# A change to a kernel

A Trainium2 kernel in raw Bass. Each change is traced through the code before it is run; then its result is given, and at the end why.

## The inputs

From the reference program:

~~~python
kernel_name = 'mk_gnn_resnorm_d1_gnn_r32_950bf6'
~~~

The reference program's inputs, by name, type and shape:

~~~text
x: float32 [50000, 128]
src: int32 [50000]
dst: int32 [50000]
edge_attr_3: float32 [50000, 3]
edge_weight: float32 [50000]
L0_gnn_W_up0: float32 [32, 32]
L0_gnn_W_up1: float32 [32, 32]
L0_gnn_mlp_w0: float32 [8, 64]
L0_gnn_mlp_b0: float32 [64]
L0_gnn_mlp_w1: float32 [64, 64]
L0_gnn_mlp_b1: float32 [64]
L0_gnn_mlp_w2: float32 [64, 128]
L0_gnn_mlp_b2: float32 [128]
L0_gnn_W_out0: float32 [64, 32]
L0_gnn_W_out1: float32 [64, 32]
~~~

## The kernel

This version passes the check below. Parts that the changes do not touch are left out, as marked.

~~~python
from contextlib import ExitStack
import concourse.bass as bass
from concourse import mybir
from concourse.alu_op_type import AluOpType as ALU
F32 = mybir.dt.float32
I32 = mybir.dt.int32
ACT = mybir.ActivationFunctionType
AX_X = mybir.AxisListType.X
P = 128
N = 50000
E = 50000
D = 128
MUL = 32
NB = 8
HID = 64
AVG = 16.0
EPS = 1e-5
G = 4
ROWE = G * P
UNITS = -(-E // ROWE)
FULL = E // ROWE
TILES = UNITS * G
PAIRS = UNITS // 2
LAG = 6
RING = 4
SRING = 8
STATS_AFTER = 4
NORM_AFTER = STATS_AFTER + 1
RATE = 3 / 4
FAR = 100.0
DENSE_FROM = 4
SPARE = (G + 1) * P
MIDW = 9 * MUL
ROWS = 13
CHUNK = P * ROWS
CHUNKS = N // CHUNK
REST = N - CHUNKS * CHUNK
PIECE = 625
PIECES = N // PIECE
PIECES_FIRST = 2
ROUNDS = 3
SSTEPS = 5 + 3 * ROUNDS
RSQRT_BITS = float(0x5f3759df)
assert UNITS % 2 == 0 and LAG <= SRING and (UNITS - 2) % SRING == 0 and UNITS <= P and FULL == UNITS - 1 and FULL >= 96
assert NORM_AFTER > STATS_AFTER and NORM_AFTER > RING // 2 and (UNITS - 2) % RING == 0 and CHUNKS % 2 == 0 and PIECES % 2 == 0 and N % PIECE == 0 and REST <= P
def bass_gnn(nc, x, src, dst, edge_vec, edge_len, W_up0, W_up1, w0, b0, w1, b1, w2, b2, W_out0, W_out1, out):
    acc = nc.dram_tensor("acc", (N + SPARE, D), F32, kind="Internal").ap()
    ctx = ExitStack()
    with ctx:
        def sb(name, shape, dt=F32):
            return ctx.enter_context(nc.sbuf_tensor(name, shape, dt))
        def psum(name, shape):
            return ctx.enter_context(nc.psum_tensor(name, shape, F32))
        def sem(name):
            return ctx.enter_context(nc.semaphore(name))
        ident = sb("ident", [P, P])
        backward = sb("backward", [P, P])
        earlier = sb("earlier", [P, P])
        dump_row = sb("dump_row", [P, G], I32)
        dump_rowf = sb("dump_rowf", [P, G])
        zeros = sb("zeros", [P, SPARE // P, D])
# ... lines 62 to 74 left out
        src_raw = sb("src_raw", [UNITS, G, P], I32)
        dst_raw = sb("dst_raw", [UNITS, G, P], I32)
        src_rawf = sb("src_rawf", [UNITS, G, P])
        dst_rawf = sb("dst_rawf", [UNITS, G, P])
# ... lines 79 to 85 left out
        meet_too = sb("meet_too", [1, 2, TILES])
        piece_int = sb("piece_int", [1, UNITS], I32)
        pieces = sb("pieces", [1, UNITS])
        meet_unit = sb("meet_unit", [1, UNITS])
        by_index = sb("by_index", [1, PAIRS])
        scatter_orders = sb("scatter_orders", [1, UNITS], I32)
        least = [sb(f"least{k}", [1, 2 * P]) for k in range(2)]
        final_int = sb("final_int", [1, PAIRS], I32)
        rising = sb("rising", [1, PAIRS])
        final = sb("final", [1, 1 + PAIRS])
        fresh = sb("fresh", [1, PAIRS])
        half_chunk = sb("half_chunk", [1, PAIRS])
        dense_orders = sb("dense_orders", [1, NORM_AFTER + PAIRS], I32)
        done_count = sb("done_count", [1, 3], I32)
        dst_all = sb("dst_all", [P, UNITS, G])
        gap_all = sb("gap_all", [P, UNITS, G])
        index = sb("index", [P, UNITS, 2, G], I32)
        vec_all = sb("vec_all", [P, TILES, 3])
        vec_sq = sb("vec_sq", [P, TILES, 3])
        norm = sb("norm", [P, TILES])
        len_all = sb("len_all", [P, TILES])
        beyond = sb("beyond", [P, TILES])
        len_clip = sb("len_clip", [P, TILES])
        basis_all = sb("basis_all", [P, TILES, NB])
# ... lines 110 to 126 left out
        total = sb("total", [P, 4, ROWS, D])
        normed = sb("normed", [P, 2, ROWS, D])
        stats = sb("stats", [P, ROWS, 6])
        mean = sb("mean", [P, ROWS])
        half_gap = sb("half_gap", [P, ROWS])
        gap_sq = sb("gap_sq", [P, ROWS])
        var = sb("var", [P, ROWS])
        bits = sb("bits", [P, ROWS], I32)
        rstd = sb("rstd", [P, 2, ROWS])
        shift = sb("shift", [P, 2, ROWS])
# ... lines 137 to 196 left out
        total_in = [sem(f"total_in{b}") for b in range(2)]
# ... lines 198 to 201 left out
        stored = [sem(f"stored{b}") for b in range(2)]
        block = ctx.enter_context(nc.Block())
        WEIGHT_DMAS = 1 + 3 + G + 2 + 2 + 4 + 1 + 4
# ... lines 205 to 219 left out
        def column(v):
            return v.rearrange("(k a) -> k a", a=1)
        def wide(a, axis, n):
            a = a.unsqueeze(axis)
            shape = list(a.shape)
            shape[axis] = n
            return a.broadcast_to(shape)
        def turns(a, w):
            return a.rearrange("p (j w) (r q) -> p w q j r", w=2, r=2)[:, w]
        def row_tiles(a, w):
            return a[:, w:w + 3:2, 0:UNITS].rearrange("p q (j r) -> p q j r", r=2)
        @block.sync
        def _(sp):
            load_edges(sp, [(dst_raw, dst, 1), (vec_raw, edge_vec, 3)])
            sp.wait_ge(zeroed, 1)
            sp.dma_start(acc[N:N + SPARE, :].rearrange("(p k) d -> p k d", p=P), zeros[:, :, :]).then_inc(spare_rows, 16)
            def copy(h, b, waits=True):
                if waits:
                    sp.wait_ge(acc_init[b], 16 * h)
                    sp.sem_inc(sp_passed, 1)
                rows = bass.ds(N - PIECE - (2 * h + b) * PIECE, PIECE)
                to, of = (a[rows, :].rearrange("n d -> (n d)").rearrange("(p f) -> p f", p=P) for a in (acc, x))
                sp.dma_start(to, of).then_inc(acc_init[b], 16)
            for k in range(PIECES_FIRST):
                copy(k // 2, k % 2, waits=k >= 2)
            sp.wait_ge(consts, 1)
            sp.dma_start(up_raw[0:MUL, 0:MUL], W_up0).then_inc(loaded, 16)
            for c in range(3):
                rows = up_raw[MUL + c:MUL + c + 3 * (MUL - 1) + 1:3, MUL * (c + 1):MUL * (c + 2)]
                sp.dma_start(rows, W_up1).then_inc(loaded, 16)
            for i in range(G):
                sp.dma_start(mlp0_raw[NB * i:NB * (i + 1), i // 2, HID * (i % 2):HID * (i % 2 + 1)], w0
                             ).then_inc(loaded, 16)
            for s in range(2):
                half = slice(HID * s, HID * (s + 1))
                sp.dma_start(mlp1[half, half], w1).then_inc(loaded, 16)
                sp.dma_start(mlp2[half, s, :], w2).then_inc(loaded, 16)
                sp.dma_start(bias0[half, :], column(b0)).then_inc(loaded, 16)
                sp.dma_start(bias1[half, :], column(b1)).then_inc(loaded, 16)
            sp.dma_start(bias2[:, :], b2.partition_broadcast(P)).then_inc(loaded, 16)
            for h in range(2):
                for k in range(2):
                    w = W_out0 if h == 0 and k == 0 else W_out1
                    sp.dma_start(out_raw[2 * MUL * k:2 * MUL * (k + 1), h, MUL * k:MUL * (k + 1)], w
                                 ).then_inc(loaded, 16)
            with sp.Fori(PIECES_FIRST // 2, PIECES // 2) as h:
                for b in range(2):
                    copy(h, b)
            for b in range(2):
                sp.wait_ge(acc_init[b], 16 * (PIECES // 2))
            sp.wait_ge(tables, 1)
            def load(h, b):
                c = 2 * h + b
                sp.wait_ge(stats_ready, c + 1)
                sp.wait_ge(normed_ready, c + 1)
                sp.dma_start(total[:, bass.ds(2 * (h % 2) + b, 1), :, :].rearrange("p b r d -> p (b r d)"),
                             acc[bass.ds(N - CHUNK - c * CHUNK, CHUNK), :].rearrange("(p r) d -> p (r d)", p=P)
                             ).then_inc(total_in[b], 16)
            def landed(j):
                for i in range(G):
                    sp.wait_ge(slot_done[1][i], 16 * j + 32)
            def store(h, b):
                c = 2 * h + b
                sp.wait_ge(normed_ready, c + 5)
                sp.sem_inc(sp_passed, 1)
                sp.dma_start(out[bass.ds(N - CHUNK - c * CHUNK, CHUNK), :].rearrange("(p r) d -> p (r d)", p=P),
                             normed[:, b, :, :].rearrange("p r d -> p (r d)")).then_inc(stored[b], 16)
            def orders_of(at):
                order = sp.value_load(dense_orders[0:1, bass.ds(at, 1)], min_val=0, max_val=2 * CHUNKS - 2)
                return [(order // 4, b, (order // 2 if b else order) % 2) for b in range(2)]
            def pair(j, stores=True):
                if stores:
                    for h, b, now in orders_of(j + 1):
                        with sp.If(now):
                            store(h, b)
                for h, b, now in orders_of(j + NORM_AFTER):
                    with sp.If(now):
                        landed(j)
                        load(h, b)
            with sp.Fori(0, PAIRS - 1) as j:
                pair(j)
            pair(PAIRS - 1, stores=False)
            landed(PAIRS - 1)
            done = sp.value_load(done_count[0:1, 0:1], min_val=0, max_val=CHUNKS - 1)
            with sp.If(done % 2):
                load(done // 2, 1)
            with sp.If(CHUNKS - 1 - done):
                with sp.Fori((done + 1) // 2, CHUNKS // 2) as h:
                    for b in range(2):
                        load(h, b)
            sp.wait_ge(stats_ready, CHUNKS + 1)
            sp.wait_ge(normed_ready, CHUNKS + 1)
            sp.dma_start(total[0:REST, CHUNKS % 4, 0, :], acc[0:REST, :]).then_inc(total_in[0], 16)
            for b in range(2):
                sp.wait_ge(stored[b], 16 * (CHUNKS // 2 + 2 - b))
        @block.gpsimd
        def _(pool):
            pool.memset(src_raw[96:UNITS, :, :], 0).then_inc(cleared, 1)
            pool.iota(dst_raw[96:UNITS, :, :], [[0, G], [1, P]], base=N + G * P, channel_multiplier=0).then_inc(cleared, 1)
            pool.memset(len_raw[96:UNITS, :, :], 0.0).then_inc(cleared, 1)
            pool.memset(vec_raw[96:UNITS, :, :, :], 0.0).then_inc(cleared, 1)
            pool.wait_ge(cleared, 4)
# ... lines 322 to 325 left out
            for k in range(NB):
                pool.memset(minus_k[:, k:k + 1], float(-k))
            pool.memset(ident[:, :], 0.0)
            pool.memset(backward[:, :], 0.0)
            pool.iota(by_index[:, :], [[1, PAIRS]], base=0, channel_multiplier=0,
                      allow_small_or_imprecise_dtypes=True)
            pool.memset(final[:, :], 0.0)
            pool.memset(dense_orders[:, :], 0)
            pool.memset(meet[:, :, :], 0.0)
            for a in least:
                pool.memset(a[:, :], float(N))
            pool.memset(earlier[:, :], 1.0).then_inc(consts, 1)
            pool.wait_ge(consts, 2)
# ... lines 339 to 344 left out
            def landed(n):
                return slot_done[n // G % 2][n % G], 16 * (n // G // 2) + 32
            def here(u, i):
                return (slot_done[u][i], 16) if u < 2 else (gathered[u % 2][i], 16 * (u // 2))
            def gathers(u):
                if u >= SRING:
                    pool.wait_ge(senderT_ps, u - SRING + 1)
                for i in range(G):
                    if u >= 1:
                        pool.wait_ge(*here(u - 1, i))
                    pool.indirect_dma_start(sender[:, u % SRING, i, :], None, x,
                                            bass.IndirectOffsetOnAxis(ap=index[:, u, 0, i:i + 1], axis=0)
                                            ).then_inc(here(u, i)[0], 16)
            def scatters(v):
# ... lines 359 to 364 left out
                for i in range(G):
# ... lines 366 to 368 left out
                    for of in (n - 2, n - 1) if i == 0 else (n - 1,):
                        if of >= 0:
                            to, count_after = landed(of)
                            pool.wait_ge(to, count_after - 16 + 16 * meets)
                    pool.sem_inc(pool_passed, 1)
                    pool.indirect_dma_start(acc, bass.IndirectOffsetOnAxis(ap=index[:, v, 1, i:i + 1], axis=0),
# ... lines 375 to 386 left out
        def _(pe):
# ... lines 388 to 428 left out
            def hidden0(u, k):
                b = k % 2
                pe.wait_ge(basisT_ready, u + 1)
                for q in range(2):
                    mm = pe.matmul(ps_hid[:, q, :], mlp0[:, q, :], basisT[:, b, :], start=True, stop=True)
                mm.then_inc(hid0_ps, 1)
            def hidden1(u, k):
                pe.wait_ge(hid0_ready, u + 1)
                pe.matmul(ps_hid[:, 2:4, :], mlp1[:, :], hid0[:, k % 2, :], start=True, stop=True
                          ).then_inc(hid1_ps, 1)
            def project_up(u, k):
                b = k % 2
                pe.wait_ge(senderT_ready, u + 1)
                if k >= 1:
                    pe.wait_ge(up_used, u)
                for i in range(G):
                    mm = pe.matmul(ps_up[:, i, :], senderT[:, b, P * i:P * (i + 1)], up[:, :], start=True, stop=True)
                mm.then_inc(up_ps, 1)
            def radial(u, k):
                b = k % 2
                pe.wait_ge(hid1_ready, u + 1)
                for i in range(G):
                    mm = pe.matmul(ps_wts[:, i, :], hid1[:, b, P * (i // 2):P * (i // 2 + 1)], mlp2[:, i % 2, :],
                                   start=True, stop=True)
                mm.then_inc(wts_ps, 1)
            def sums(v, k, r):
                b = k % 2
                if r == 0:
                    pe.wait_ge(mid_ready, v + 1)
                if k >= 1:
                    pe.wait_ge(sum_ready[r], v)
                for i in range(2):
                    for h in range(2):
                        mm = pe.matmul(ps_sum[r][:, i, h, :], mid[:, b, 2 * r + i, P * h:P * (h + 1)],
                                       same[:, b, 2 * r + i, :], start=True, stop=True)
                mm.then_inc(sum_ps[r], 1)
            def project_out(v, k):
                b = k % 2
                if k >= 1:
                    pe.wait_ge(msg_ready, v)
                for i in range(G):
                    if i % 2 == 0:
                        pe.wait_ge(sum_ready[i // 2], v + 1)
                    for h in range(2):
                        mm = pe.matmul(ps_msg[:, i, 2 * MUL * h:2 * MUL * (h + 1)], sumT[:, b, i, h, :],
                                       outw[:, h, :], start=True, stop=True)
                mm.then_inc(msg_ps, 1)
            def unit(u, k, following=True, tail=False):
                if not tail:
                    hidden0(u, k)
                    project_up(u, k)
                if k >= 1:
                    sums(u - 1, k - 1, 0)
                if not tail:
                    hidden1(u, k)
                if k >= 1:
                    sums(u - 1, k - 1, 1)
                if not tail:
                    radial(u, k)
                if following and not tail:
                    turn(u + 1, k + 1)
                if k >= 1:
                    project_out(u - 1, k - 1)
# ... lines 492 to 501 left out
        def _(act):
            load_edges(act, [(src_raw, src, 1), (len_raw, edge_len, 1)])
            for b in range(2):
                act.dma_start(start[:, b:b + 1], column(b0)).then_inc(stored[b], 16)
            len_units = len_all[:, :].rearrange("p (v i) -> p v i", i=G)
            vec_units = vec_all[:, :, :].rearrange("p (v i) c -> p v i c", i=G)
# ... lines 508 to 517 left out
            act.wait_ge(act_pre, 1)
            act.activation(basis_all[:, :, :], basis_all[:, :, :], ACT.Exp, scale=-0.5).then_inc(act_pre, 1)
            act.wait_ge(dve_pre, 5)
            act.activation(norm[:, :], norm[:, :], ACT.Sqrt).then_inc(act_pre, 1)
# ... lines 522 to 531 left out
            def stage(u, k):
                b = k % 2
                act.copy(basis[:, b, :].rearrange("p (i k) -> p i k", k=NB), basis_all[:, bass.ds(u * G, G), :])
                act.copy(dst_now[:, b, :], dst_all[:, bass.ds(u, 1), :].rearrange("p v i -> p (v i)")
                         ).then_inc(basis_staged, 1)
            def sums_out(v, k, r):
                b = k % 2
                act.wait_ge(sum_ps[r], v + 1)
                act.copy(sumT[:, b, 2 * r:2 * r + 2, :, :], ps_sum[r][:, :, :, :]).then_inc(sum_ready[r], 1)
            def msg_out(v, k):
                b = k % 2
                act.wait_ge(msg_ps, v + 1)
                slot = bass.ds(v % RING, 1)
                if k >= RING:
                    for i in range(G):
                        act.wait_ge(slot_done[b][i], 8 * (v - b) - 8 * RING + 32)
                act.copy(msg[:, slot, :, 0:MUL].rearrange("p s i k -> p (s i) k"), ps_msg[:, :, 0:MUL])
                act.copy(msg[:, slot, :, MUL:D].rearrange("p s i (k c) -> p (s i) c k", c=3),
                         ps_msg[:, :, MUL:D].rearrange("p i (c k) -> p i c k", c=3)).then_inc(msg_ready, 1)
            def turned(u, k, stage_next=True):
                b = k % 2
                act.wait_ge(basisT_ps, u + 1)
                act.copy(basisT[:, b, :], ps_hid[0:G * NB, 2, :]).then_inc(basisT_ready, 1)
                act.wait_ge(senderT_ps, u + 1)
                act.copy(senderT[:, b, :], ps_sT[:, :]).then_inc(senderT_ready, 1)
                if stage_next:
                    stage(u + 2, k)
            def silu0(u, k):
                act.wait_ge(hid0_ps, u + 1)
                act.activation(hid0[:, k % 2, :], ps_hid[:, 0:2, :].rearrange("p q e -> p (q e)"), ACT.Silu,
                               bias=bias0[:, :]).then_inc(hid0_ready, 1)
            def unit(u, k, tail=False, meanwhile=None):
                b = k % 2
                if not tail:
                    silu0(u, k)
                if k >= 1:
                    sums_out(u - 1, k - 1, 0)
                if not tail:
                    act.wait_ge(hid1_ps, u + 1)
                    act.activation(hid1[:, b, :], ps_hid[:, 2:4, :].rearrange("p q e -> p (q e)"), ACT.Silu,
                                   bias=bias1[:, :]).then_inc(hid1_ready, 1)
                if k >= 1:
                    sums_out(u - 1, k - 1, 1)
                if meanwhile is not None:
                    meanwhile()
                if not tail and not (isinstance(u, int) and u + 1 >= UNITS):
                    turned(u + 1, k + 1, stage_next=not isinstance(u, int) or u + 3 < UNITS)
                if k >= 1:
                    msg_out(u - 1, k - 1)
            act.wait_ge(prepared, 4)
            act.wait_ge(act_pre, 2)
            act.sem_inc(stats_ready, 2)
            act.sem_inc(normed_ready, 4)
            def normalise(h, b, part, rows=ROWS, parts=P, store=False):
                c = 2 * h + b
                if part == 0:
                    act.wait_ge(shift_ready, c + 1)
                    act.wait_ge(stored[b], 16 * h + 16)
                quarter = bass.ds(2 * (h % 2) + b, 1)
                half = (rows + 1) // 2
                for r in (range(half, rows) if part else range(half)):
                    mm = act.activation(normed[0:parts, b, r, :],
                                        total[0:parts, quarter, r, :].rearrange("p b d -> p (b d)"), ACT.Identity,
                                        scale=rstd[0:parts, b, r:r + 1], bias=shift[0:parts, b, r:r + 1])
                if part == 0 and rows > 1:
                    return
                mm.then_inc(normed_ready, 1)
                if not store:
                    return
                act.wait_ge(normed_ready, c + 5)
                if parts == P:
                    to = out[bass.ds(N - CHUNK - c * CHUNK, CHUNK), :].rearrange("(p r) d -> p (r d)", p=P)
                    act.dma_start(to, normed[:, b, :, :].rearrange("p r d -> p (r d)")).then_inc(stored[b], 16)
                else:
                    act.dma_start(out[0:parts, :], normed[0:parts, b, 0, :]).then_inc(stored[b], 16)
            def pair(j, k):
                order = act.value_load(dense_orders[0:1, bass.ds(j, 1)], min_val=0, max_val=2 * CHUNKS - 2)
                for part in range(2):
                    def dense():
                        for b in range(2):
                            with act.If((order // 2 if b else order) % 2):
                                normalise(order // 4, b, part)
                    unit(2 * j + part, k + part, meanwhile=dense)
            stage(0, 0)
            stage(1, 1)
            turned(0, 0)
            first = RING // 2 + 1
            for u in range(2 * first):
                unit(u, u)
            act.wait_ge(tables, 1)
            with act.Fori(first, PAIRS - 2) as j:
                pair(j, 2 * first)
            for j in range(PAIRS - 2, PAIRS):
                pair(j, 2 * j)
            unit(UNITS, UNITS, tail=True)
            done = act.value_load(done_count[0:1, 2:3], min_val=0, max_val=CHUNKS - 1)
            with act.If(done % 2):
                for part in range(2):
                    normalise(done // 2, 1, part, store=True)
            with act.If(CHUNKS - 1 - done):
                with act.Fori((done + 1) // 2, CHUNKS // 2) as h:
                    for b in range(2):
                        for part in range(2):
                            normalise(h, b, part, store=True)
            normalise(CHUNKS // 2, 0, 0, 1, REST, store=True)
        @block.vector
        def _(dve):
            dve.memset(zeros[:, :, :], 0.0).then_inc(zeroed, 1)
            dve.wait_ge(edges_in, 16 * 12)
            dve.tensor_copy(src_rawf[:, :, :], src_raw[:, :, :])
            dve.tensor_copy(dst_rawf[:, :, :], dst_raw[:, :, :]).then_inc(edges_f32, 1)
            dve.wait_ge(edges_f32, 1)
            dve.tensor_reduce(low_raw[:, :], dst_rawf[:, :, :], AX_X, ALU.min).then_inc(tile_ends, 1)
            dve.tensor_reduce(high_raw[:, :], dst_rawf[:, :, :], AX_X, ALU.max).then_inc(tile_ends, 1)
            dve.wait_ge(planes, 1)
# ... lines 647 to 653 left out
            for w in range(2):
                dve.tensor_scalar(turns(low[:, :, :], w), row_tiles(ps_high[0:1, :, :], w), -1.0, float(N - 1),
                                  ALU.mult, ALU.add)
                mm = dve.tensor_scalar(turns(high[:, :, :], w), row_tiles(ps_low[0:1, :, :], w), -1.0, float(N - 1),
                                       ALU.mult, ALU.add)
            mm.then_inc(prepared, 1)
            dve.wait_ge(act_planes, 4)
# ... lines 661 to 665 left out
            dve.wait_ge(act_planes, 4)
            dve.tensor_scalar(len_clip[:, :], len_all[:, :], 0.0, 1.0, ALU.max, ALU.min).then_inc(dve_pre, 1)
            dve.tensor_scalar(beyond[:, :], len_all[:, :], 1.0, FAR, ALU.is_gt, ALU.mult).then_inc(dve_pre, 1)
            dve.wait_ge(dve_pre, 2)
            dve.tensor_tensor(len_clip[:, :], len_clip[:, :], beyond[:, :], ALU.add).then_inc(dve_pre, 1)
            dve.tensor_tensor(vec_sq[:, :, :], vec_all[:, :, :], vec_all[:, :, :], ALU.mult).then_inc(dve_pre, 1)
            dve.wait_ge(dve_pre, 4)
            dve.tensor_reduce(norm[:, :], vec_sq[:, :, :], AX_X, ALU.add).then_inc(dve_pre, 1)
            def directions():
                dve.wait_ge(act_pre, 3)
                dve.tensor_scalar(norm[:, :], norm[:, :], 1e-12, None, ALU.add).then_inc(dve_pre, 1)
                dve.wait_ge(dve_pre, 6)
                dve.reciprocal(norm[:, :], norm[:, :]).then_inc(dve_pre, 1)
                dve.wait_ge(dve_pre, 7)
                dve.tensor_tensor(vec_all[:, :, :], vec_all[:, :, :], wide(norm[:, :], 2, 3), ALU.mult
                                  ).then_inc(directions_ready, 1)
                dve.wait_ge(directions_ready, 1)
            steps = [0]
            def link(ins):
                steps[0] += 1
                ins.then_inc(table_step, 1)
                dve.wait_ge(table_step, steps[0])
            def make_scatter_orders():
                lo, hi = (a[:, :, :].rearrange("p v i -> p (v i)") for a in (low, high))
                for apart in range(1, 3):
                    n = TILES - apart
                    dve.tensor_tensor(meet[:, apart - 1, apart:TILES], hi[:, 0:n], lo[:, apart:TILES], ALU.is_ge)
                    mm = dve.tensor_tensor(meet_too[:, apart - 1, apart:TILES], hi[:, apart:TILES], lo[:, 0:n], ALU.is_ge)
                link(mm)
                for apart in range(1, 3):
                    mm = dve.tensor_tensor(meet[:, apart - 1, apart:TILES], meet[:, apart - 1, apart:TILES],
                                           meet_too[:, apart - 1, apart:TILES], ALU.mult)
                link(mm)
                link(dve.tensor_tensor(meet[:, 0, :], meet[:, 0, :], meet[:, 1, :], ALU.max))
                link(dve.tensor_reduce(meet_unit[:, :], meet[:, 0, :].rearrange("p (v i) -> p v i", i=G), AX_X, ALU.max))
                link(dve.tensor_reduce(pieces[:, :], high[:, :, :], AX_X, ALU.max))
                link(dve.tensor_scalar(piece_int[:, :], pieces[:, :], -(PIECE - 1) / 2, 1.0 / PIECE, ALU.add, ALU.mult))
                link(dve.tensor_copy(pieces[:, :], piece_int[:, :]))
                link(dve.tensor_scalar(pieces[:, :], pieces[:, :], 1.0, float(PIECES - 1), ALU.max, ALU.min))
                dve.scalar_tensor_tensor(out=scatter_orders[:, :], in0=pieces[:, :], scalar=2.0, in1=meet_unit[:, :],
                                         op0=ALU.mult, op1=ALU.add).then_inc(scatter_tables, 1)
            def make_dense_orders():
                link(dve.tensor_reduce(least[0][:, 0:UNITS], low[:, :, :], AX_X, ALU.min))
                link(dve.tensor_copy(least[1][:, 0:UNITS], least[0][:, 1:UNITS + 1]))
                now, reach = 1, 1
                link(dve.tensor_scalar(least[0][:, 0:UNITS], least[1][:, 0:UNITS], float(N), None, ALU.min))
                now = 0
                while reach < UNITS:
                    link(dve.tensor_tensor(least[1 - now][:, 0:UNITS], least[now][:, 0:UNITS],
                                           least[now][:, reach:UNITS + reach], ALU.min))
                    now, reach = 1 - now, 2 * reach
                by_pair = least[now][:, 0:UNITS].rearrange("p (j b) -> p j b", b=2)[:, :, 1]
                link(dve.tensor_scalar(final_int[:, :], by_pair, -(CHUNK - 1) / 2, 1.0 / CHUNK, ALU.add, ALU.mult))
                link(dve.tensor_copy(rising[:, :], final_int[:, :]))
                link(dve.tensor_scalar(rising[:, :], rising[:, :], float(CHUNKS - 1), None, ALU.min))
                link(dve.memset(rising[:, 0:DENSE_FROM], 0.0))
                link(dve.scalar_tensor_tensor(out=least[0][:, P:P + PAIRS], in0=by_index[:, :], scalar=-RATE,
                                              in1=rising[:, :], op0=ALU.mult, op1=ALU.add))
                now, reach = 0, 1
                while reach < PAIRS:
                    link(dve.tensor_tensor(least[1 - now][:, P:P + PAIRS], least[now][:, P:P + PAIRS],
                                           least[now][:, P - reach:P + PAIRS - reach], ALU.min))
                    now, reach = 1 - now, 2 * reach
                link(dve.scalar_tensor_tensor(out=least[now][:, P:P + PAIRS], in0=by_index[:, :], scalar=RATE,
                                              in1=least[now][:, P:P + PAIRS], op0=ALU.mult, op1=ALU.add))
                link(dve.tensor_scalar(final_int[:, :], least[now][:, P:P + PAIRS], -0.4, None, ALU.add))
                link(dve.tensor_copy(final[:, 1:1 + PAIRS], final_int[:, :]))
                for k, after in enumerate((0, STATS_AFTER, NORM_AFTER)):
                    dve.tensor_copy(done_count[:, k:k + 1], final[:, PAIRS - after:PAIRS - after + 1])
                link(dve.tensor_tensor(fresh[:, :], final[:, 1:1 + PAIRS], final[:, 0:PAIRS], ALU.subtract))
                link(dve.tensor_scalar(rising[:, :], final[:, 1:1 + PAIRS], -1.0, 0.0, ALU.add, ALU.max))
                link(dve.tensor_scalar(final_int[:, :], rising[:, :], -0.5, 0.5, ALU.add, ALU.mult))
                link(dve.tensor_copy(half_chunk[:, :], final_int[:, :]))
                link(dve.scalar_tensor_tensor(out=rising[:, :], in0=half_chunk[:, :], scalar=-2.0, in1=rising[:, :],
                                              op0=ALU.mult, op1=ALU.add))
                link(dve.scalar_tensor_tensor(out=fresh[:, :], in0=rising[:, :], scalar=1.0, in1=fresh[:, :],
                                              op0=ALU.add, op1=ALU.mult))
                dve.scalar_tensor_tensor(out=dense_orders[:, NORM_AFTER:NORM_AFTER + PAIRS], in0=half_chunk[:, :],
                                         scalar=4.0, in1=fresh[:, :], op0=ALU.mult, op1=ALU.add).then_inc(tables, 1)
                dve.wait_ge(tables, 1)
            make_scatter_orders()
            dve.wait_ge(loaded, 16 * WEIGHT_DMAS)
            def equal_receivers(u, k):
                b = k % 2
                dst_col = dst_all[:, bass.ds(u, 1), :].rearrange("p v i -> p (v i)")
                dve.wait_ge(dst_ps, u + 1)
                if k >= 2:
                    dve.wait_ge(sum_ps[1], u - 1)
                dve.tensor_tensor(same[:, b, :, :], ps_dst[:, :, :], wide(dst_col, 2, P), ALU.is_equal
                                  ).then_inc(same_ready, 1)
                dve.wait_ge(same_ready, u + 1)
                for i in range(G):
                    mm = dve.tensor_tensor_reduce(junk[:, b, i, :], same[:, b, i, :], earlier[:, :], 1.0, 0.0,
                                                  ALU.mult, ALU.add, count[:, b, i:i + 1])
                mm.then_inc(counted, 1)
            def receiver_rows(u, k, step):
                b = k % 2
                if step == 0:
                    dve.wait_ge(counted, u + 1)
                    dve.scalar_tensor_tensor(out=rowf[:, b, :], in0=count[:, b, :], scalar=1.0,
                                             in1=gap_all[:, bass.ds(u, 1), :].rearrange("p v i -> p (v i)"),
                                             op0=ALU.min, op1=ALU.mult).then_inc(rowf_ready, 1)
                else:
                    dve.wait_ge(rowf_ready, u + 1)
                    dve.tensor_tensor(index[:, bass.ds(u, 1), 1, :].rearrange("p s i -> p (s i)"),
                                      rowf[:, b, :], dst_all[:, bass.ds(u, 1), :].rearrange("p v i -> p (v i)"),
                                      ALU.add).then_inc(rows_ready, 1)
            def products(u, k):
                b = k % 2
                y = vec_all[:, bass.ds(u * G, G), :]
                w, md = wts[:, b, :, :], mid[:, b, :, :]
                s, v = ps_up[:, :, 0:MUL], ps_up[:, :, MUL:D].rearrange("p i (c k) -> p i c k", c=3)
                pairs = md[:, :, 0:8 * MUL].rearrange("p i (c k) -> p i c k", c=4)
                pj = proj[:, b, :, :].rearrange("p i (c k) -> p i c k", c=3)
                dve.wait_ge(up_ps, u + 1)
                dve.tensor_tensor(pj, v, wide(y, 3, MUL), ALU.mult).then_inc(dve_step, 1)
                receiver_rows(u, k, 0)
                dve.wait_ge(dve_step, 2 * u + 1)
                dve.tensor_reduce(dot[:, b, :, :], pj.rearrange("p i c k -> p i k c"), AX_X, ALU.add
                                  ).then_inc(dve_step_dot, 1)
                receiver_rows(u, k, 1)
                dve.wait_ge(wts_ps, u + 1)
                dve.tensor_tensor(w, ps_wts[:, :, :], wide(bias2[:, :], 1, G), ALU.add).then_inc(wts_ready, 1)
                dve.wait_ge(wts_ready, u + 1)
                dve.tensor_tensor(md[:, :, 8 * MUL:9 * MUL], w[:, :, MUL:2 * MUL], s, ALU.mult
                                  ).then_inc(dve_step, 1)
                dve.tensor_tensor(md[:, :, 0:MUL], w[:, :, 0:MUL], s, ALU.mult)
                dve.tensor_tensor(pairs[:, :, 1:4, MUL:2 * MUL], v, wide(w[:, :, 2 * MUL:3 * MUL], 2, 3), ALU.mult
                                  ).then_inc(up_used, 1)
                dve.wait_ge(dve_step, 2 * u + 2)
                dve.tensor_tensor(pairs[:, :, 1:4, 0:MUL], wide(md[:, :, 8 * MUL:9 * MUL], 2, 3), wide(y, 3, MUL),
                                  ALU.mult)
                dve.wait_ge(dve_step_dot, u + 1)
                dve.tensor_tensor(md[:, :, MUL:2 * MUL], w[:, :, 3 * MUL:D], dot[:, b, :, :], ALU.mult
                                  ).then_inc(mid_ready, 1)
            def unit(u, k, following=True):
                products(u, k)
                if following:
                    equal_receivers(u + 1, k + 1)
            def moments(h, b, rows=ROWS, parts=P):
                c = 2 * h + b
                quarter = bass.ds(2 * (h % 2) + b, 1)
                dve.wait_ge(total_in[b], 16 * h + 16)
                for r in range(rows):
                    mm = dve.bn_stats(stats[0:parts, r, :], total[0:parts, quarter, r, :].rearrange("p b d -> p (b d)"))
                mm.then_inc(stats_ready, 1)
            def statistics(h, b, rows=ROWS, parts=P):
                c = 2 * h + b
                st = stats[0:parts, 0:rows, :]
                mn, hg, gs = (a[0:parts, 0:rows] for a in (mean, half_gap, gap_sq))
                vr, rs, sh, bt = (a for a in (var[0:parts, 0:rows], rstd[0:parts, b, 0:rows],
                                              shift[0:parts, b, 0:rows], bits[0:parts, 0:rows]))
                step = SSTEPS * c
                dve.wait_ge(stats_ready, c + 3)
                dve.tensor_tensor(mn, st[:, :, 1], st[:, :, 4], ALU.add)
                dve.tensor_tensor(vr, st[:, :, 2], st[:, :, 5], ALU.add)
                dve.tensor_tensor(hg, st[:, :, 1], st[:, :, 4], ALU.subtract).then_inc(stat_step, 1)
                dve.wait_ge(stat_step, step + 1)
                dve.scalar_tensor_tensor(out=gs, in0=hg, scalar=0.25, in1=hg, op0=ALU.mult, op1=ALU.mult)
                dve.tensor_scalar(vr, vr, 1.0 / D, EPS, ALU.mult, ALU.add).then_inc(stat_step, 1)
                dve.wait_ge(stat_step, step + 2)
                dve.tensor_tensor(vr, vr, gs, ALU.add).then_inc(stat_step, 1)
                dve.wait_ge(stat_step, step + 3)
                dve.tensor_scalar(bt, vr.bitcast(I32), 1, None, ALU.logical_shift_right).then_inc(stat_step, 1)
                dve.wait_ge(stat_step, step + 4)
                dve.wait_ge(normed_ready, c + 3)
                dve.tensor_scalar(rs.bitcast(I32), bt, -1.0, RSQRT_BITS, ALU.mult, ALU.add).then_inc(stat_step, 1)
                for k in range(ROUNDS):
                    dve.wait_ge(stat_step, step + 5 + 3 * k)
                    dve.tensor_tensor(gs, rs, rs, ALU.mult).then_inc(stat_step, 1)
                    dve.wait_ge(stat_step, step + 6 + 3 * k)
                    dve.scalar_tensor_tensor(out=gs, in0=gs, scalar=-0.5, in1=vr, op0=ALU.mult, op1=ALU.mult
                                             ).then_inc(stat_step, 1)
                    dve.wait_ge(stat_step, step + 7 + 3 * k)
                    dve.scalar_tensor_tensor(out=rs, in0=gs, scalar=1.5, in1=rs, op0=ALU.add, op1=ALU.mult
                                             ).then_inc(stat_step, 1)
                dve.wait_ge(stat_step, step + SSTEPS)
                dve.scalar_tensor_tensor(out=sh, in0=mn, scalar=-0.5, in1=rs, op0=ALU.mult, op1=ALU.mult
                                         ).then_inc(shift_ready, 1)
            def pair(j, k, last=False):
                order = dve.value_load(dense_orders[0:1, bass.ds(j + NORM_AFTER - STATS_AFTER, 1)], min_val=0,
                                       max_val=2 * CHUNKS - 2)
                for part in range(2):
                    unit(2 * j + part, k + part, following=part == 0 or not last)
                    for b in range(2):
                        with dve.If((order // 2 if b else order) % 2):
                            (statistics if part else moments)(order // 4, b)
            directions()
            equal_receivers(0, 0)
            unit(0, 0)
            unit(1, 1)
            make_dense_orders()
            with dve.Fori(1, PAIRS - 1) as j:
                pair(j, 4)
            pair(PAIRS - 1, UNITS - 2, last=True)
            done = dve.value_load(done_count[0:1, 1:2], min_val=0, max_val=CHUNKS - 1)
            with dve.If(done % 2):
                moments(done // 2, 1)
                statistics(done // 2, 1)
            with dve.If(CHUNKS - 1 - done):
                with dve.Fori((done + 1) // 2, CHUNKS // 2) as h:
                    for b in range(2):
                        moments(h, b)
                        statistics(h, b)
            moments(CHUNKS // 2, 0, 1, REST)
            statistics(CHUNKS // 2, 0, 1, REST)
_INS = ['x', 'src', 'dst', 'edge_attr_3', 'edge_weight', 'L0_gnn_W_up0', 'L0_gnn_W_up1', 'L0_gnn_mlp_w0',
        'L0_gnn_mlp_b0', 'L0_gnn_mlp_w1', 'L0_gnn_mlp_b1', 'L0_gnn_mlp_w2', 'L0_gnn_mlp_b2', 'L0_gnn_W_out0',
        'L0_gnn_W_out1']
def kernel(**inputs):
    import numpy as _np
    import concourse.bacc as _bacc
    from concourse import mybir as _mybir
    from concourse.bass_utils import run_bass_kernel_spmd as _run
    nc = _bacc.Bacc("TRN2", target_bir_lowering=False, num_devices=1)
    arrays, args = {}, []
    for name in _INS:
        a = _np.ascontiguousarray(inputs[name])
        arrays[f"in_{name}_dram"] = a
        args.append(nc.dram_tensor(f"in_{name}_dram", a.shape, _mybir.dt.from_np(a.dtype), kind="ExternalInput").ap())
    args.append(nc.dram_tensor("out_0_dram", (N, D), F32, kind="ExternalOutput").ap())
# ... lines 887 to 890 left out
~~~

## The check

Each version is built for the chip and then run in the instruction-level simulator with its race detector on. The run must end, and the outputs must be finite and agree with the reference within bounds. A version can fail by a data race, a semaphore race, a deadlock, NaN or inf, wrong values, a read of memory that it has not written, or a refusal by the build. The simulator fills memory that was never written with NaN and refuses most reads of bytes that still belong to an earlier tile.

## Change 1, to the kernel above

~~~diff
--- before.py
+++ after.py
@@ -33,8 +33,10 @@
 MIDW = 9 * MUL
 ROWS = 13
 CHUNK = P * ROWS
-CHUNKS = N // CHUNK
-REST = N - CHUNKS * CHUNK
+STEP = CHUNK - 6
+CHUNKS = 30
+REST_ROWS = 2
+REST = P * REST_ROWS
 PIECE = 625
 PIECES = N // PIECE
 PIECES_FIRST = 2
@@ -42,7 +44,7 @@
 SSTEPS = 5 + 3 * ROUNDS
 RSQRT_BITS = float(0x5f3759df)
 assert UNITS % 2 == 0 and LAG <= SRING and (UNITS - 2) % SRING == 0 and UNITS <= P and FULL == UNITS - 1 and FULL >= 96
-assert NORM_AFTER > STATS_AFTER and NORM_AFTER > RING // 2 and (UNITS - 2) % RING == 0 and CHUNKS % 2 == 0 and PIECES % 2 == 0 and N % PIECE == 0 and REST <= P
+assert NORM_AFTER > STATS_AFTER and NORM_AFTER > RING // 2 and (UNITS - 2) % RING == 0 and CHUNKS % 2 == 0 and PIECES % 2 == 0 and N % PIECE == 0 and N - CHUNK - (CHUNKS - 1) * STEP in range(REST + 1)
 def bass_gnn(nc, x, src, dst, edge_vec, edge_len, W_up0, W_up1, w0, b0, w1, b1, w2, b2, W_out0, W_out1, out):
     acc = nc.dram_tensor("acc", (N + SPARE, D), F32, kind="Internal").ap()
     ctx = ExitStack()
@@ -97,6 +99,8 @@
         half_chunk = sb("half_chunk", [1, PAIRS])
         dense_orders = sb("dense_orders", [1, NORM_AFTER + PAIRS], I32)
         done_count = sb("done_count", [1, 3], I32)
+        done_odd = sb("done_odd", [1, 3])
+        done_half = sb("done_half", [1, 3], I32)
         dst_all = sb("dst_all", [P, UNITS, G])
         gap_all = sb("gap_all", [P, UNITS, G])
         index = sb("index", [P, UNITS, 2, G], I32)
@@ -273,7 +277,7 @@
                 sp.wait_ge(stats_ready, c + 1)
                 sp.wait_ge(normed_ready, c + 1)
                 sp.dma_start(total[:, bass.ds(2 * (h % 2) + b, 1), :, :].rearrange("p b r d -> p (b r d)"),
-                             acc[bass.ds(N - CHUNK - c * CHUNK, CHUNK), :].rearrange("(p r) d -> p (r d)", p=P)
+                             acc[bass.ds(N - CHUNK - c * STEP, CHUNK), :].rearrange("(p r) d -> p (r d)", p=P)
                              ).then_inc(total_in[b], 16)
             def landed(j):
                 for i in range(G):
@@ -282,7 +286,7 @@
                 c = 2 * h + b
                 sp.wait_ge(normed_ready, c + 5)
                 sp.sem_inc(sp_passed, 1)
-                sp.dma_start(out[bass.ds(N - CHUNK - c * CHUNK, CHUNK), :].rearrange("(p r) d -> p (r d)", p=P),
+                sp.dma_start(out[bass.ds(N - CHUNK - c * STEP, CHUNK), :].rearrange("(p r) d -> p (r d)", p=P),
                              normed[:, b, :, :].rearrange("p r d -> p (r d)")).then_inc(stored[b], 16)
             def orders_of(at):
                 order = sp.value_load(dense_orders[0:1, bass.ds(at, 1)], min_val=0, max_val=2 * CHUNKS - 2)
@@ -300,16 +304,18 @@
                 pair(j)
             pair(PAIRS - 1, stores=False)
             landed(PAIRS - 1)
-            done = sp.value_load(done_count[0:1, 0:1], min_val=0, max_val=CHUNKS - 1)
+            done = sp.value_load(done_count[0:1, 0:1], min_val=0, max_val=CHUNKS)
+            half = sp.value_load(done_half[0:1, 0:1], min_val=0, max_val=CHUNKS // 2 - 1)
             with sp.If(done % 2):
-                load(done // 2, 1)
-            with sp.If(CHUNKS - 1 - done):
+                load(half, 1)
+            with sp.If(CHUNKS // 2 - (done + 1) // 2):
                 with sp.Fori((done + 1) // 2, CHUNKS // 2) as h:
                     for b in range(2):
                         load(h, b)
             sp.wait_ge(stats_ready, CHUNKS + 1)
             sp.wait_ge(normed_ready, CHUNKS + 1)
-            sp.dma_start(total[0:REST, CHUNKS % 4, 0, :], acc[0:REST, :]).then_inc(total_in[0], 16)
+            sp.dma_start(total[:, CHUNKS % 4, 0:REST_ROWS, :].rearrange("p r d -> p (r d)"),
+                         acc[0:REST, :].rearrange("(p r) d -> p (r d)", p=P)).then_inc(total_in[0], 16)
             for b in range(2):
                 sp.wait_ge(stored[b], 16 * (CHUNKS // 2 + 2 - b))
         @block.gpsimd
@@ -582,7 +588,7 @@
             act.wait_ge(act_pre, 2)
             act.sem_inc(stats_ready, 2)
             act.sem_inc(normed_ready, 4)
-            def normalise(h, b, part, rows=ROWS, parts=P, store=False):
+            def normalise(h, b, part, rows=ROWS, store=False):
                 c = 2 * h + b
                 if part == 0:
                     act.wait_ge(shift_ready, c + 1)
@@ -590,20 +596,18 @@
                 quarter = bass.ds(2 * (h % 2) + b, 1)
                 half = (rows + 1) // 2
                 for r in (range(half, rows) if part else range(half)):
-                    mm = act.activation(normed[0:parts, b, r, :],
-                                        total[0:parts, quarter, r, :].rearrange("p b d -> p (b d)"), ACT.Identity,
-                                        scale=rstd[0:parts, b, r:r + 1], bias=shift[0:parts, b, r:r + 1])
-                if part == 0 and rows > 1:
+                    mm = act.activation(normed[:, b, r, :],
+                                        total[:, quarter, r, :].rearrange("p b d -> p (b d)"), ACT.Identity,
+                                        scale=rstd[:, b, r:r + 1], bias=shift[:, b, r:r + 1])
+                if part == 0:
                     return
                 mm.then_inc(normed_ready, 1)
                 if not store:
                     return
                 act.wait_ge(normed_ready, c + 5)
-                if parts == P:
-                    to = out[bass.ds(N - CHUNK - c * CHUNK, CHUNK), :].rearrange("(p r) d -> p (r d)", p=P)
-                    act.dma_start(to, normed[:, b, :, :].rearrange("p r d -> p (r d)")).then_inc(stored[b], 16)
-                else:
-                    act.dma_start(out[0:parts, :], normed[0:parts, b, 0, :]).then_inc(stored[b], 16)
+                to = out[bass.ds(N - CHUNK - c * STEP, CHUNK) if rows == ROWS else slice(0, REST), :]
+                act.dma_start(to.rearrange("(p r) d -> p (r d)", p=P),
+                              normed[:, b, 0:rows, :].rearrange("p r d -> p (r d)")).then_inc(stored[b], 16)
             def pair(j, k):
                 order = act.value_load(dense_orders[0:1, bass.ds(j, 1)], min_val=0, max_val=2 * CHUNKS - 2)
                 for part in range(2):
@@ -624,16 +628,18 @@
             for j in range(PAIRS - 2, PAIRS):
                 pair(j, 2 * j)
             unit(UNITS, UNITS, tail=True)
-            done = act.value_load(done_count[0:1, 2:3], min_val=0, max_val=CHUNKS - 1)
+            done = act.value_load(done_count[0:1, 2:3], min_val=0, max_val=CHUNKS)
+            half = act.value_load(done_half[0:1, 2:3], min_val=0, max_val=CHUNKS // 2 - 1)
             with act.If(done % 2):
                 for part in range(2):
-                    normalise(done // 2, 1, part, store=True)
-            with act.If(CHUNKS - 1 - done):
+                    normalise(half, 1, part, store=True)
+            with act.If(CHUNKS // 2 - (done + 1) // 2):
                 with act.Fori((done + 1) // 2, CHUNKS // 2) as h:
                     for b in range(2):
                         for part in range(2):
                             normalise(h, b, part, store=True)
-            normalise(CHUNKS // 2, 0, 0, 1, REST, store=True)
+            for part in range(2):
+                normalise(CHUNKS // 2, 0, part, REST_ROWS, store=True)
         @block.vector
         def _(dve):
             dve.memset(zeros[:, :, :], 0.0).then_inc(zeroed, 1)
@@ -715,9 +721,9 @@
                                            least[now][:, reach:UNITS + reach], ALU.min))
                     now, reach = 1 - now, 2 * reach
                 by_pair = least[now][:, 0:UNITS].rearrange("p (j b) -> p j b", b=2)[:, :, 1]
-                link(dve.tensor_scalar(final_int[:, :], by_pair, -(CHUNK - 1) / 2, 1.0 / CHUNK, ALU.add, ALU.mult))
+                link(dve.tensor_scalar(final_int[:, :], by_pair, -(STEP - 1) / 2 - (CHUNK - STEP), 1.0 / STEP, ALU.add, ALU.mult))
                 link(dve.tensor_copy(rising[:, :], final_int[:, :]))
-                link(dve.tensor_scalar(rising[:, :], rising[:, :], float(CHUNKS - 1), None, ALU.min))
+                link(dve.tensor_scalar(rising[:, :], rising[:, :], float(CHUNKS), None, ALU.min))
                 link(dve.memset(rising[:, 0:DENSE_FROM], 0.0))
                 link(dve.scalar_tensor_tensor(out=least[0][:, P:P + PAIRS], in0=by_index[:, :], scalar=-RATE,
                                               in1=rising[:, :], op0=ALU.mult, op1=ALU.add))
@@ -731,7 +737,10 @@
                 link(dve.tensor_scalar(final_int[:, :], least[now][:, P:P + PAIRS], -0.4, None, ALU.add))
                 link(dve.tensor_copy(final[:, 1:1 + PAIRS], final_int[:, :]))
                 for k, after in enumerate((0, STATS_AFTER, NORM_AFTER)):
-                    dve.tensor_copy(done_count[:, k:k + 1], final[:, PAIRS - after:PAIRS - after + 1])
+                    done = final[:, PAIRS - after:PAIRS - after + 1]
+                    dve.tensor_copy(done_count[:, k:k + 1], done)
+                    link(dve.tensor_scalar(done_odd[:, k:k + 1], done, float(CHUNKS - 1), None, ALU.min))
+                    dve.tensor_scalar(done_half[:, k:k + 1], done_odd[:, k:k + 1], -0.5, 0.5, ALU.add, ALU.mult)
                 link(dve.tensor_tensor(fresh[:, :], final[:, 1:1 + PAIRS], final[:, 0:PAIRS], ALU.subtract))
                 link(dve.tensor_scalar(rising[:, :], final[:, 1:1 + PAIRS], -1.0, 0.0, ALU.add, ALU.max))
                 link(dve.tensor_scalar(final_int[:, :], rising[:, :], -0.5, 0.5, ALU.add, ALU.mult))
@@ -802,19 +811,18 @@
                 products(u, k)
                 if following:
                     equal_receivers(u + 1, k + 1)
-            def moments(h, b, rows=ROWS, parts=P):
+            def moments(h, b, rows=ROWS):
                 c = 2 * h + b
                 quarter = bass.ds(2 * (h % 2) + b, 1)
                 dve.wait_ge(total_in[b], 16 * h + 16)
                 for r in range(rows):
-                    mm = dve.bn_stats(stats[0:parts, r, :], total[0:parts, quarter, r, :].rearrange("p b d -> p (b d)"))
+                    mm = dve.bn_stats(stats[:, r, :], total[:, quarter, r, :].rearrange("p b d -> p (b d)"))
                 mm.then_inc(stats_ready, 1)
-            def statistics(h, b, rows=ROWS, parts=P):
+            def statistics(h, b, rows=ROWS):
                 c = 2 * h + b
-                st = stats[0:parts, 0:rows, :]
-                mn, hg, gs = (a[0:parts, 0:rows] for a in (mean, half_gap, gap_sq))
-                vr, rs, sh, bt = (a for a in (var[0:parts, 0:rows], rstd[0:parts, b, 0:rows],
-                                              shift[0:parts, b, 0:rows], bits[0:parts, 0:rows]))
+                st = stats[:, 0:rows, :]
+                mn, hg, gs, vr, bt = (a[:, 0:rows] for a in (mean, half_gap, gap_sq, var, bits))
+                rs, sh = (a[:, b, 0:rows] for a in (rstd, shift))
                 step = SSTEPS * c
                 dve.wait_ge(stats_ready, c + 3)
                 dve.tensor_tensor(mn, st[:, :, 1], st[:, :, 4], ALU.add)
@@ -858,17 +866,18 @@
             with dve.Fori(1, PAIRS - 1) as j:
                 pair(j, 4)
             pair(PAIRS - 1, UNITS - 2, last=True)
-            done = dve.value_load(done_count[0:1, 1:2], min_val=0, max_val=CHUNKS - 1)
+            done = dve.value_load(done_count[0:1, 1:2], min_val=0, max_val=CHUNKS)
+            half = dve.value_load(done_half[0:1, 1:2], min_val=0, max_val=CHUNKS // 2 - 1)
             with dve.If(done % 2):
-                moments(done // 2, 1)
-                statistics(done // 2, 1)
-            with dve.If(CHUNKS - 1 - done):
+                moments(half, 1)
+                statistics(half, 1)
+            with dve.If(CHUNKS // 2 - (done + 1) // 2):
                 with dve.Fori((done + 1) // 2, CHUNKS // 2) as h:
                     for b in range(2):
                         moments(h, b)
                         statistics(h, b)
-            moments(CHUNKS // 2, 0, 1, REST)
-            statistics(CHUNKS // 2, 0, 1, REST)
+            moments(CHUNKS // 2, 0, REST_ROWS)
+            statistics(CHUNKS // 2, 0, REST_ROWS)
 _INS = ['x', 'src', 'dst', 'edge_attr_3', 'edge_weight', 'L0_gnn_W_up0', 'L0_gnn_W_up1', 'L0_gnn_mlp_w0',
         'L0_gnn_mlp_b0', 'L0_gnn_mlp_w1', 'L0_gnn_mlp_b1', 'L0_gnn_mlp_w2', 'L0_gnn_mlp_b2', 'L0_gnn_W_out0',
         'L0_gnn_W_out1']
~~~

### Trace

1. The diff, in order.
- Constants: STEP = 1664 - 6 = 1658, CHUNKS = 30 (50000 // 1664 is also 30), REST_ROWS = 2, REST = 256 (was 80). The assert now tests N - CHUNK - 29*STEP.
- New SBUF tiles: `done_odd` [1, 3] F32 and `done_half` [1, 3] I32.
- sp: `load` and `store` row bases step by STEP. The tail reads `done_half` and has a new condition. The rest load covers 128 partitions x 2 rows.
- act: `normalise` loses `parts`, its early return is now plain `part == 0`, and the store address steps by STEP. The tail changes likewise, and the rest runs in two parts.
- dve: the chunk-count formula, the clamp to CHUNKS, `done_odd`/`done_half` writes, `moments`/`statistics` without `parts`, and the tail.

2. Row cover. The base of chunk c is 48336 - 1658c. c = 0 covers 48336..49999, c = 1 covers 46678..48341, c = 15 covers 23466..25129, c = 29 covers 254..1917. The assert value is 50000 - 1664 - 48082 = 254, inside range(257). The rest covers 0..255. Every row is covered, with no access out of bounds. Rows 48336..48341 belong to both chunk 0 and chunk 1. Each neighbouring pair shares 6 rows, and chunk 29 shares rows 254 and 255 with the rest.

3. Is a chunk loaded before its last scatter? In reversed row numbers, chunk c spans c*1658 to c*1658 + 1663. So n chunks are final when the least remaining row m is at least 1658n + 6. The new formula is (m - 6 - 828.5)/1658 rounded, which is floor((m - 6)/1658). At m = 50000 it gives 30.15, so 30, within the clamp. At m = 0 it gives -0.503, which would round to -1, but `rising[:, 0:DENSE_FROM]` is overwritten with 0 for the first four pairs. A least row below 6 after pair 3 would need late edges at the top rows; how the edges are laid out is in omitted lines (`load_edges`, 647 to 653), so nothing is concluded from it.

4. Can the count 30 break an order word? For final = 30: `rising` = 29, half = (29 - 0.5)*0.5 = 14.25, so 14, parity 1. The word is 56 + 1*(1 + 1) = 58 = 2*CHUNKS - 2, so it fits `max_val`.

5. `done_half`: done = 0 gives -0.25, so 0; 1 gives 0.25, so 0; 3 gives 1.25, so 1; 29 gives 14.25, so 14; 30 is clamped to 29 and gives 14. It stays within 0..14 and equals done // 2 for odd counts, the only counts under which `half` is used. `done_odd` is written under `link(...)`, which waits on `table_step` before it is read. `done_half` for k = 2 is followed by the linked `fresh` subtraction and many more linked steps before `tables`; the readers on sp and act wait for `tables`, and dve has `dve.wait_ge(tables, 1)`. The bytes are written before they are read.

6. Tail conditions. done = 28: If(15 - 14), loop h = 14 handles chunks 28 and 29. done = 29: chunk (14, 1) by `half`, then 15 - 15 = 0, so it is skipped. done = 30: 30 % 2 = 0 and 15 - 15 = 0, both skipped. done = 27: chunk (13, 1), then h = 14. Each chunk runs once, so the counts on `stats_ready`, `normed_ready` and `stored` stay whole.

7. The rest chunk. It is c = 30, h = 15, b = 0, quarter 2*(15 % 2) = 2 = CHUNKS % 4. The load waits `normed_ready` >= 31; with the initial 4, chunks 0..26 are normalised, so chunk 26's use of quarter 2 is over. In `normalise`, rows = 2 gives half = 1: part 0 does r = 0, part 1 does r = 1 and then increments `normed_ready` once. The final sp wait is 16*(15 + 2) = 272 on `stored[0]` (initial 16, fifteen chunks, the rest) and 256 on `stored[1]`. These agree. The new reads span all 128 partitions, each loaded with 2 rows.

8. The shared `acc` rows are only read twice by loads, after their final scatters. For these `acc` rows, reads against reads need no order. That leaves `out`.

9. What orders two stores over their shared 6 rows? sp's `store` for chunk c has `sp.wait_ge(normed_ready, c + 5)` and then `sp.dma_start(out[bass.ds(N - CHUNK - c * STEP, CHUNK), :]...).then_inc(stored[b], 16)`. For c = 0 it writes 48336..49999 and increments `stored[0]`. For c = 1 it waits for `normed_ready` >= 6 and writes 46678..48341 on `stored[1]`. Rows 48336..48341 are written by both. `normed_ready` comes from act's arithmetic, not from a store's landing.

10. Could `stored` close it indirectly? `act.wait_ge(stored[b], 16 * h + 16)` before chunk c covers the initial 16 plus h stores of the same parity, so chunk c - 2 has landed. For c = 1 it requires only the initial 16 on `stored[1]`; for c = 2 it requires store 0. Store c - 1 is never waited for. A middle trip, c = 15 (h = 7, b = 1): `stored[1]` >= 128 proves store 13, while store 14, sharing rows 25124..25129, is on `stored[0]`.

11. Does the shared sp queue order them? The Trainium skill's DMA page says that two DMAs through the same engine are not ordered as to writes, and that the completion semaphore is the ordering available. In the tail the stores move to act's queue, so the first act store and the last sp store also overlap across two issuers. In that tail, if `done` is 28 or less, act issues chunk 28 and then 29 with only `act.wait_ge(normed_ready, c + 5)` between; the rest, chunk 30, waits for store 28 on `stored[0]` but not for store 29, which shares rows 254 and 255.

12. Do the equal values matter? Both stores hold normalised results of the same `acc` rows, so the numbers would match whichever lands last. The accesses nevertheless remain two unordered writes to the same DRAM bytes. Before the change the ranges were disjoint (step 1664, then rest 0..79), so those waits sufficed.

13. Weighing. Counts, table values, tail control and the rest chunk hold on the printed lines. The overlap in `out` between neighbouring stores has no ordering wait, is present for any input and starts with chunks 0 and 1. The expected first failure is a DRAM write-write race between neighbouring chunk stores. The remaining doubt is whether the detector counts two same-queue stores as unordered, though the switch from sp to act also lacks an order.

Verdict before the run: it fails with a data race (chance of passing: 20 in 100).

### Result

The version failed with a data race.

~~~text
RaceCondition: Single-core race (core 0)
WRITE(out_0_dram) without proper synchronization with prior op WRITE(out_0_dram) that updates stored0 to 32, but this WRITE only waited on stored0 >= 16. Both are SDMA packets (numbered per (queue, engine) ring, over the whole run, in the order their producers registered them): prior is packets on HWDGE queue of SP (qSPDynamicHW) engines 0,1,2,3,4,5,6,7,8,9,10,11,12,13,14,15 (#111 on engine 0); current is packets on HWDGE queue of SP (qSPDynamicHW) engines 0,1,2,3,4,5,6,7,8,9,10,11,12,13,14,15 (#113 on engine 0): the two DMAs spray these bytes over their engines differently (or the simulator d [cut]
Prior Instruction I-169 :  SP DMACopy out=[dt.float32@out_0_dram_set:R[SP_tmp_167][[1664, 128], [1, 1664]], R64[SP_bcreg1_lo:SP_bcreg1_hi]] in=[dt.float32@normed_set:[[3328, 128], [1, 1664]], R64[SP_bcreg1_lo:SP_bcreg1_hi]] queue=qSPDynamicHW mode=Copy oob_is_err=True cce_op=AluOpType.bypass single_packet=False ant_dge_precooked=True  update:S[stored0]+=16
Current Instruction I-198 :  SP DMACopy out=[dt.float32@out_0_dram_set:R[SP_tmp_196][[1664, 128], [1, 1664]], R64[SP_bcreg1_lo:SP_bcreg1_hi]] in=[dt.float32@normed_set+1664:[[3328, 128], [1, 1664]], R64[SP_bcreg1_lo:SP_bcreg1_hi]] queue=qSPDynamicHW mode=Copy oob_is_err=True cce_op=AluOpType.bypass single_packet=False ant_dge_precooked=True  update:S[stored1]+=16
~~~

## Trying a fix

Steps 9 to 11 found this: I-169 is chunk 0's store, `stored0` to 32; I-198 is chunk 1's, on `stored1`, with only `stored0 >= 16` behind it. Each store must wait for its predecessor on the other semaphore, at both issuers, rest included. The message is cut at its parenthesis.

~~~diff
--- before.py
+++ after.py
@@ -286,4 +286,5 @@
                 c = 2 * h + b
                 sp.wait_ge(normed_ready, c + 5)
+                sp.wait_ge(stored[1 - b], 16 * h + 16 * b + 16)
                 sp.sem_inc(sp_passed, 1)
                 sp.dma_start(out[bass.ds(N - CHUNK - c * STEP, CHUNK), :].rearrange("(p r) d -> p (r d)", p=P),
@@ -606,4 +607,5 @@
                     return
                 act.wait_ge(normed_ready, c + 5)
+                act.wait_ge(stored[1 - b], 16 * h + 16 * b + 16)
                 to = out[bass.ds(N - CHUNK - c * STEP, CHUNK) if rows == ROWS else slice(0, REST), :]
                 act.dma_start(to.rearrange("(p r) d -> p (r d)", p=P),
~~~

Chunk 1 now needs `stored[0]` at 32, chunk 2 needs `stored[1]` at 32, and the rest needs it at 256, which includes chunk 29. The chain crosses from sp to act. Every awaited store is issued earlier, so no cycle appears, and the next increment on each awaited semaphore follows its wait. The risks are extra register use for the counts and a fault in the tail or tables that the first race hid. Chance of passing: 85 in 100.

The patched version passed the check.

The run confirms that the check passes with both waits in place; neither hunk was tested alone, and the patched version was not run on a chip. The patch cures the fault: every store to `out`, the rest included, now follows the landing of its predecessor. It gives up the overlap in time of neighbouring stores but keeps the change's chunks and 128-partition rest. The printed code shows no other store to `out` to mend.

## Why change 1 failed

The deciding rule is on the Trainium skill's DMA page: only a completion semaphore orders the writes of two DMAs. Before the change, step 1664 and a rest of rows 0..79 kept all the stores disjoint.

On a chip the writes would also be unordered, but both carry the same normalisation of the same final `acc` rows, so the code gives equal bytes in either order (not run).

The trace in hindsight. The trace's forecast was right. Steps 9 to 11 decided it.

One clause of step 11 is false: "with only `act.wait_ge(normed_ready, c + 5)` between". Between the stores of chunks 28 and 29, part 0 also waits `shift_ready` >= 30 and `stored[1]` >= 16*14 + 16 = 240. That count proves store 27, not 28, so the finding stands. Step 3 also misstates a number: at m = 50000 its formula gives (50000 - 6 - 828.5)/1658 = 29.65 before rounding, while 30.15 is (m - 6)/1658 before the floor. Both give 30, so nothing changes.

The result settles the doubt in step 13: these two stores on sp's queue count as unordered. Step 3's doubt about rows below 6 rested on left-out lines and is not what failed. The patched version leaves that part unchanged.

To carry over. When a change makes neighbouring chunks of an output overlap, check that each store is ordered, directly or through other waits, after the completion of every earlier store whose rows it shares, since per-buffer semaphores with two buffers only prove the store two back and a shared DMA queue does not order the writes.
